# Graph network layer: edge aggregation, grouped attention, dense layers and normalization

A Trainium2 kernel in Tile, and a series of changes to it. Each change is traced through the code, then its result is given.

The edges are taken in 128 blocks of 1024: gathers fill `xs`, PE multiplies transposed edge attributes by `we` into `pe` tiles, DVE adds the two, and the Scalar engine applies `Relu`. One-hot matmuls sum the messages in `pw`, and `edge_place` spreads the sums over a window of nodes in `l2` and adds them to `xT`. Generators for 16 chunks of 512 nodes, interleaved by `Work`, carry out attention within groups of 32 nodes and the dense layers with `bank()` and `bank2()` tiles. The PE order is stated by `tc.manual_schedule` for all of this, the DVE and Activation orders until `b` reaches `NV`, and Tile places the semaphores and grants the slots. A branch under `tc.If(wide > 0)` processes the edges by a general loop.

## The inputs

The reference program's inputs, by name, type and shape:

~~~text
x: float32 [8192, 256]
src: int32 [131072]
dst: int32 [131072]
edge_attr_64: float32 [131072, 64]
L0_gnn_w_e: float32 [64, 256]
L0_gnn_b_e: float32 [256]
L0_gnn_w1: float32 [256, 256]
L0_gnn_b1: float32 [256]
L0_gnn_w2: float32 [256, 256]
L0_gnn_b2: float32 [256]
L0_gnn_bn1_g: float32 [256]
L0_gnn_bn1_b: float32 [256]
L0_gnn_in_w: float32 [768, 256]
L0_gnn_in_b: float32 [768]
L0_gnn_out_w: float32 [256, 256]
L0_gnn_out_b: float32 [256]
L0_gnn_bn2_g: float32 [256]
L0_gnn_bn2_b: float32 [256]
L0_gnn_m_w1: float32 [256, 512]
L0_gnn_m_b1: float32 [512]
L0_gnn_m_w2: float32 [512, 256]
L0_gnn_m_b2: float32 [256]
L0_gnn_bn3_g: float32 [256]
L0_gnn_bn3_b: float32 [256]
~~~

## The kernel

This version passes the check below. Parts that the changes do not touch are left out, as marked.

~~~python
from contextlib import ExitStack
import concourse.bass as bass
import concourse.tile as tile
from concourse import mybir
from concourse.bass import ds
from concourse.masks import make_identity
from concourse._compat import with_exitstack
FP = mybir.dt.float32
I32 = mybir.dt.int32
AF = mybir.ActivationFunctionType
ALU = mybir.AluOpType
AX = mybir.AxisListType
PSUM = bass.MemoryType.PSUM
DRAM = bass.MemoryType.DRAM
PE = mybir.EngineType.PE
P = 128
N, C, E, ED, H, NPG = 8192, 256, 131072, 64, 4, 32
DH = C // H
KC = C // P
BE = 1024
NB = E // BE
NH = 4
WN = P // NH
TJ = BE // NH // P
TB = NH * TJ
QR = 32
EQ = P // QR
NPB = N // NB
WB = 160
WL = 48
CH = 512
NCH = N // CH
BPC = NB // NCH
TN = CH // P
GT = P // NPG
NX = 20
ND = 2
NV = 24
TAIL = 104
SPLIT = 122
AGG_ROWS = N + 2 * P
AHEAD = 10.0
LATE = 12.0
TAIL_LATE = 9.9
TE = 1
RS = 1.0 / (1.0 + 1e-5) ** 0.5
LN_EPS = 1e-5
REST = -1.0
PAUSE = -2.0
def slack(b):
    p = min(max(0.5, b / NB), (b + 1) / NB) if b < NB // 2 else max(min(0.5, (b + 1) / NB), b / NB)
    return min(WL, -8 * (-(2 + 2 * WL * (p * (1 - p)) ** 0.5) // 8))
SLACK = [int(slack(b)) for b in range(NB)]
def first_node(b):
    return b * NPB - SLACK[b]
def window(b):
    return NPB + 2 * SLACK[b]
VECS = ["b1", "b2", "bn1_g", "bn1_b", "in_b", "out_b", "bn2_g", "bn2_b", "m_b1", "m_b2", "bn3_g", "bn3_b"]
@with_exitstack
def gnn_kernel(ctx: ExitStack, tc: tile.TileContext, x, src, dst, edge_attr, w, out):
    nc = tc.nc
    const = ctx.enter_context(tc.tile_pool(name="const", bufs=1))
    dram = ctx.enter_context(tc.tile_pool(name="dram", bufs=1, space=DRAM))
    srcd = const.tile([P, ND * NH, TJ], I32, name="srcd")
    for b in range(ND):
        for m in range(EQ):
            (nc.sync, nc.scalar)[m % 2].dma_start(
                srcd[m * QR : (m + 1) * QR, b * NH : (b + 1) * NH, :],
                src[b * BE : (b + 1) * BE].rearrange("(g j r m) -> m r g j", j=TJ, r=QR, m=EQ)[m],
            )
    ident = const.tile([P, P], FP, name="ident")
    make_identity(nc, ident)
    iota_n = const.tile([P, WB], FP, name="iota_n")
    nc.gpsimd.iota(iota_n, pattern=[[1, WB]], base=0, channel_multiplier=0, allow_small_or_imprecise_dtypes=True)
    iota_p = const.tile([P, 1], FP, name="iota_p")
    nc.gpsimd.iota(iota_p, pattern=[[0, 1]], base=0, channel_multiplier=1, allow_small_or_imprecise_dtypes=True)
    eps_t = const.tile([P, 1], FP, name="eps_t")
    nc.vector.memset(eps_t, LN_EPS)
    sel = const.tile([P, P], FP, name="sel")
    nc.vector.memset(sel, 0.0)
    for h in range(2):
        nc.vector.memset(sel[h * ED : h * ED + 1, :], 1.0)
    xb = dram.tile([N, C], FP, name="xb")
    agg = dram.tile([AGG_ROWS, C], FP, name="agg")
    srci = const.tile([P, NB, TB], I32, name="srci")
    rel = const.tile([P, NB, TB], FP, name="rel")
    wrow = const.tile([P, NB], FP, name="wrow")
    width = const.tile([1, 1], I32, name="width")
    we = const.tile([P, C], FP, name="we")
    be = const.tile([P, C], FP, name="be")
    w1 = const.tile([P, KC, C], FP, name="w1")
    w2 = const.tile([P, KC, C], FP, name="w2")
    mw1 = const.tile([P, KC, 2 * C], FP, name="mw1")
    mw2 = const.tile([P, 2 * KC, C], FP, name="mw2")
    inT = const.tile([P, KC, 3 * C], FP, name="inT")
    outT = const.tile([P, KC, C], FP, name="outT")
    nrows = sum(w[v].shape[0] // P for v in VECS)
    vec = const.tile([P, nrows], FP, name="vec")
# ... lines 99 to 104 left out
    def v_(name, i=0, n=1):
        return vec[:, col[name][0] + i : col[name][0] + i + n]
    bd = const.tile([P, TN, H, GT, NPG], FP, name="bd")
    s1 = const.tile([P, KC], FP, name="s1")
    s2 = const.tile([P, KC], FP, name="s2")
    s3 = const.tile([P, KC], FP, name="s3")
    s12 = const.tile([P, KC], FP, name="s12")
    cA = const.tile([P, KC], FP, name="cA")
    c3 = const.tile([P, KC], FP, name="c3")
    diag = const.tile([P, KC, P], FP, name="diag")
    c3row = const.tile([P, C], FP, name="c3row")
    fast = ExitStack()
    epool = fast.enter_context(tc.tile_pool(name="edge", bufs=1))
    npool = fast.enter_context(tc.tile_pool(name="node", bufs=1))
    pps = fast.enter_context(tc.tile_pool(name="fast_ps", bufs=1, space=PSUM))
    def bank():
        return pps.tile([P, CH], FP, name="at", tag="at", bufs=3)
    def bank2():
        return pps.tile([P, 2, CH], FP, name="pe", tag="pe", bufs=2)
    xs_of, fetches, marks, mark_at = {}, [], [], [0.0, 0]
    def matmul(ps, *args, **kw):
        ins = nc.tensor.matmul(ps, *args, **kw).ins
        if marks and marks[-1][1] is ps.tensor:
            marks.pop()
        marks.append([mark_at[0], ps.tensor, ins])
    def begin(t, spread=0.0):
        new = marks[mark_at[1] :]
        for i, mark in enumerate(new):
            mark[0] += spread * (i + 1) / len(new)
        mark_at[:] = [t, len(marks)]
    def hold_fetches():
        i = 0
        for n, fetch in enumerate(fetches):
            if n:
                tc.add_manual_dep(
# ... lines 140 to 144 left out
            if i:
                tc.add_manual_dep(
# ... lines 147 to 149 left out
    def gather(b):
        xs = epool.tile([P, NH, TJ, C], FP, name="xs", tag="xs", bufs=4)
        for h in range(NH):
            for j in range(TJ):
                idx = srcd[:, b * NH + h, j : j + 1] if b < ND else srci[:, b, h * TJ + j : h * TJ + j + 1]
                fetches.append(
# ... lines 156 to 164 left out
    def load_edges(b):
        ea = ea_of[b] = epool.tile([P, QR + NH * EQ * ED], FP, name="ea", tag="ea", bufs=2)
        for j in range(TJ):
            for i in range(ED // QR):
                p0, c0 = j * ED + i * QR, (1 - i) * QR
                nc.sync.dma_start(
                    ea[p0 : p0 + QR, c0 : c0 + NH * EQ * ED].rearrange("r (g d) -> r g d", g=NH),
                    edge_attr[b * BE : (b + 1) * BE, :].rearrange("(g j r m) d -> j r g (m d)", j=TJ, r=QR, m=EQ)[j],
                )
# ... lines 174 to 176 left out
    def between():
        for do in spots:
            do()
    def edge_transpose(b):
        ea = ea_of.pop(b)
        eaT = eaT_of[b] = epool.tile([P, NH * EQ, QR], FP, name="eaT", tag="eaT", bufs=2)
        nc.vector.transpose(eaT, ea[:, QR:].rearrange("p (g d) -> p g d", d=ED)[:, :, :QR])
    pe_of, msg_of, oh_of, pw_of, newest = {}, {}, {}, {}, {}
    def edge_products(b, pairs=range(0, NH, 2)):
        eaT = eaT_of[b].rearrange("p (h m) r -> p h (m r)", h=NH)
        for h in pairs:
            pe = bank2().rearrange("p i (u c) -> p i u c", u=2)
            half = [slice(i * ED, (i + 1) * ED) for i in range(2)]
            if b < NX:
                for i, rows in enumerate(half):
                    matmul(
                        pe[:, i], sel[rows, :], be[rows, None, :].to_broadcast([ED, 2, C]), start=True, stop=False, skip_group_check=True
                    )
            for u in range(2):
                for i, rows in enumerate(half):
                    matmul(
                        pe[:, i, u, :], eaT[rows, h + u], we[rows, :], start=(b >= NX), stop=True, skip_group_check=True
                    )
            pe_of[b, h] = pe
    def next_edges(b):
        if b < NB:
            edge_transpose(b)
        if b + 2 < NB:
            load_edges(b + 2)
    def edge_messages(b, pairs=range(0, NH, 2), of_pair=range(2)):
        xs = xs_of[b]
        if b not in msg_of:
            msg_of[b] = epool.tile([P, NH, TJ, C], FP, name="msg", tag="msg", bufs=3)
        msg = msg_of[b]
        n = 2 if b < NB - 1 else 1
        for h in pairs:
            pe = pe_of[b, h]
            for u in of_pair[::n]:
                hs = slice(h + u, h + u + n)
                for js in [slice(0, TJ)] if n == 2 or h + u < NH - 1 else [slice(j, j + 1) for j in range(TJ)]:
                    nc.vector.tensor_add(
                        msg[:, hs, js].rearrange("p u i c -> p i u c"), pe[:, js, u : u + n, :],
                        xs[:, hs, js].rearrange("p u i c -> p i u c"),
                    )
                    nc.scalar.activation(msg[:, hs, js], msg[:, hs, js], AF.Relu)
        between()
    def edge_hot(b):
        oh = oh_of[b] = epool.tile([P, TB, WN], FP, name="oh", tag="oh", bufs=2)
        for t0 in range(0, TB, TB // 2):
            ts = slice(t0, t0 + TB // 2)
            nc.vector.tensor_tensor(
                oh[:, ts],
                iota_n[:, None, :WN].to_broadcast([P, TB // 2, WN]),
                rel[:, b, ts, None].to_broadcast([P, TB // 2, WN]),
                ALU.is_equal,
            )
    def group_sums(pw, i, b, turns):
        for h, j in turns:
            matmul(
                pw[h * WN : (h + 1) * WN, i, :], oh_of[b][:, h * TJ + j, :], msg_of[b][:, h, j, :],
                start=(j == 0), stop=(j == TJ - 1), skip_group_check=True,
            )
    def some_sums(b, turns):
        if b not in pw_of:
            pw_of[b] = pps.tile([P, 2, C], FP, name="pw", tag="pw", bufs=1)
        group_sums(pw_of[b], 0, b, turns)
    def pair_sums(i, blocks):
        if not i:
            pw_of[blocks[0]] = pps.tile([P, 2, C], FP, name="pw", tag="pw", bufs=1)
        group_sums(pw_of[blocks[0]], i, blocks[i], [(h, j) for j in range(TJ) for h in range(NH)])
    def edge_sums(blocks):
        n = len(blocks)
        pw = pw_of.pop(blocks[0], None)
        if pw is None:
            pw = pps.tile([P, 2, C], FP, name="pw", tag="pw", bufs=1)
            for i, b in enumerate(blocks):
                group_sums(pw, i, b, [(h, j) for j in range(TJ) for h in range(NH)])
        ws = epool.tile([P, 2, C], FP, name="ws", tag="ws", bufs=2)
        newest["ws"] = nc.scalar.copy(ws[:, :n], pw[:, :n]).ins
        oh2 = epool.tile([P, 2, WB], FP, name="oh2", tag="oh2")
        for i, b in enumerate(blocks):
            wn = window(b)
            nc.vector.tensor_scalar(oh2[:, i, :wn], iota_n[:, :wn], wrow[:, b : b + 1], None, ALU.is_equal)
        return blocks, ws, oh2
    def edge_place(blocks, ws, oh2):
        l2 = pps.tile([P, KC, C], FP, name="l2", tag="pw", bufs=1)
        last = len(blocks) - 1
        n = first_node(blocks[0])
        for i, b in enumerate(blocks):
            at, wn = first_node(b) - n, window(b)
            for k in range(KC):
                matmul(
                    l2[:, k, at : at + wn], ws[:, i, k * P : (k + 1) * P], oh2[:, i, :wn],
                    start=(i == 0 and k == 0), stop=(i == last), skip_group_check=True,
                )
        end = max(first_node(b) + window(b) for b in blocks)
        for c in range(max(n, 0) // CH, (min(end, N) - 1) // CH + 1):
            assert chunk[c]["v"]
            a, z = max(n, c * CH), min(end, (c + 1) * CH)
            xT = chunk[c]["xT"][:, :, a - c * CH : z - c * CH]
            newest["xT"] = nc.vector.tensor_add(xT, l2[:, :, a - n : z - n], xT).ins
    chunk = [{} for _ in range(NCH)]
    stated = [True]
    def load_nodes(n0, st, pool):
        xn = st["xn"] = pool.tile([P, TN, C], FP, name="xn", tag="xn", bufs=4)
        nc.sync.dma_start(xn, x[ds(n0, CH), :].rearrange("(t p) c -> p t c", p=P))
    with tc.tile_pool(name="setup", bufs=1) as sp:
        srci_r = npool.tile([P, BE], I32, name="srci_r", tag="y")
        nc.sync.dma_start(srci_r, src.rearrange("(s e) -> s e", s=NB))
        load_edges(0)
        dsti_r = npool.tile([P, BE], I32, name="dsti_r", tag="h1")
        for h in range(2):
            nc.sync.dma_start(we[h * ED : (h + 1) * ED, :], w["w_e"])
        load_edges(1)
        nc.sync.dma_start(be, w["b_e"][None, :].to_broadcast([P, C]))
        nc.sync.dma_start(dsti_r, dst.rearrange("(s e) -> s e", s=NB))
        in_r = npool.tile([P, 3 * KC, C], FP, name="in_r", tag="m1")
        out_r = npool.tile([P, KC, C], FP, name="out_r", tag="vn")
        vec_r = npool.tile([nrows, P], FP, name="vec_r", tag="pr")
# ... lines 296 to 302 left out
        srcf = npool.tile([P, NH * TJ, EQ, QR], FP, name="srcf", tag="zT")
# ... lines 304 to 315 left out
        nc.vector.memset(bd, 0.0)
        def turned(rows, cols, no):
            for o in range(no):
                ps = bank()[:, : KC * P].rearrange("p (k n) -> p k n", k=KC)
                for k in range(KC):
                    nc.tensor.transpose(ps[:, k, :], rows[:, o, k * P : (k + 1) * P], ident)
                nc.scalar.copy(cols[:, :, o * P : (o + 1) * P], ps)
# ... lines 323 to 329 left out
        t1 = sp.tile([P, KC], FP, name="t1")
        t2 = sp.tile([P, KC], FP, name="t2")
# ... lines 332 to 336 left out
        t3 = sp.tile([P, KC], FP, name="t3")
# ... lines 338 to 340 left out
        dstf = npool.tile([P, NH * TJ, EQ, QR], FP, name="dstf", tag="oT")
        nc.vector.tensor_copy(dstf, dsti_r.rearrange("s (t r m) -> s t m r", r=QR, m=EQ))
        dst3 = dstf.rearrange("s (h j) m r -> s h (j m r)", j=TJ)
        lo = sp.tile([P, NH], FP, name="lo")
        hi = sp.tile([P, NH], FP, name="hi")
# ... lines 346 to 354 left out
        base = sp.tile([P, 1], FP, name="base")
        top = sp.tile([P, 1], FP, name="top")
        wide_by = sp.tile([P, 1], FP, name="wide_by")
# ... lines 358 to 368 left out
        over = sp.tile([P, 3, NH], FP, name="over")
# ... lines 370 to 374 left out
        worst = sp.tile([P, 1], FP, name="worst")
        nc.vector.tensor_reduce(worst, over.rearrange("p a h -> p (a h)"), AX.X, ALU.max)
        lo2 = npool.tile([P, NH, WN], FP, name="lo2", tag="qk")
        nc.vector.tensor_copy(lo2, lo[:, :, None].to_broadcast([P, NH, WN]))
        iota_w = sp.tile([P, 1], FP, name="iota_w")
        nc.vector.tensor_copy(iota_w, iota_p)
        for h in range(1, NH):
            step = sp.tile([P, 1], FP, name="step", tag="step", bufs=2)
# ... lines 383 to 388 left out
        widthf = sp.tile([1, 1], FP, name="widthf")
# ... lines 390 to 392 left out
    def attention_front(n0, st, pool, bank):
# ... lines 394 to 397 left out
        xT = st["xT"] = pool.tile([P, KC, CH], FP, name="xT", tag="xT", bufs=4)
        hA = st["hA"] = pool.tile([P, KC, CH], FP, name="hA", tag="hA", bufs=4)
# ... lines 400 to 408 left out
        qk = st["qk"] = pool.tile([P, 2 * KC, CH], FP, name="qk", tag="qk")
        for o in range(2 * KC):
            ps = bank()
            for k in range(KC):
                matmul(
                    ps, inT[:, k, o * P : (o + 1) * P], xT[:, k, :], start=(k == 0), stop=(k == KC - 1)
                )
            nc.scalar.activation(qk[:, o, :], ps, AF.Identity, bias=v_("in_b", o))
            st["front"] = o == 2 * KC - 1
            yield 1.7
    def attention_back(st, pool, bank, bank2):
        xT, hA, qk = st["xT"], st["hA"], st["qk"]
        vn = pool.tile([P, TN, C], FP, name="vn", tag="vn")
        for t0 in range(0, TN, 2):
            ps = bank()
            for t in range(t0, t0 + 2):
                for k in range(KC):
# ... lines 426 to 432 left out
            nc.vector.tensor_copy(vn[:, t0 : t0 + 2, :].rearrange("p t c -> p (t c)"), ps)
            st["v"] = t0 + 2 == TN
            yield 1.7
        pr = pool.tile([P, TN, H, NPG], FP, name="pr", tag="pr")
        for hh in range(H // 2):
            two = bank2()
            for t in range(TN):
                for s in range(2):
                    a = t * P
                    matmul(
                        two[:, s, a : a + P],
                        qk[s * DH : (s + 1) * DH, hh, a : a + P],
                        qk[s * DH : (s + 1) * DH, KC + hh, a : a + P],
                        start=True,
                        stop=True,
                    )
            two4 = two.rearrange("p s (t k) -> p s t k", t=TN)
            for g in range(GT):
                q = slice(g * NPG, (g + 1) * NPG)
                nc.scalar.copy(pr[q, :, 2 * hh : 2 * hh + 2, :].rearrange("p t s k -> p s t k"), two4[q, :, :, q])
        st["scores"] = True
        yield 1.8
        prf = pr.rearrange("p t h k -> p (t h k)")
        pr3 = pr.rearrange("p t h k -> p (t h) k")
        mx = pool.tile([P, TN * H], FP, name="mx", tag="mx")
        nc.vector.tensor_reduce(mx, pr3, AX.X, ALU.max)
        parts = [slice(a, a + H) for a in range(0, TN * H, H)]
        for q in parts:
            nc.vector.tensor_sub(pr3[:, q], pr3[:, q], mx[:, q, None].to_broadcast([P, H, NPG]))
        nc.scalar.activation(prf, prf, AF.Exp, scale=1.0 / DH**0.5)
        yield PAUSE if stated[0] else 0.0
        sm = pool.tile([P, TN * H], FP, name="sm", tag="sm")
        nc.vector.tensor_reduce(sm, pr3, AX.X, ALU.add)
        nc.vector.reciprocal(sm, sm)
        for q in parts:
            nc.vector.tensor_mul(pr3[:, q], pr3[:, q], sm[:, q, None].to_broadcast([P, H, NPG]))
        for g in range(GT):
            q = slice(g * NPG, (g + 1) * NPG)
            nc.vector.transpose(bd[q, :, :, g, :].rearrange("p t h q -> p (t h) q"), pr3[q])
        yield REST
        oT = pool.tile([P, KC, CH], FP, name="oT", tag="oT")
        for k in range(KC):
            ps = bank()
            for t in range(TN):
                for s in range(2):
                    h = 2 * k + s
                    matmul(
                        ps[s * DH : (s + 1) * DH, t * P : (t + 1) * P],
                        vn[:, t, h * DH : (h + 1) * DH],
                        bd[:, t, h].rearrange("p g q -> p (g q)"),
                        start=True,
                        stop=True,
                    )
            nc.scalar.activation(oT[:, k, :], ps, AF.Identity, bias=v_("in_b", 2 * KC + k))
        yield 1.8
        for o in range(KC):
            ps = bank()
            for k in range(KC):
                matmul(
# ... lines 492 to 498 left out
    def dense(n0, st, pool, bank, a=0, z=CH, own=("h1", "m1", "zT", "y", "")):
# ... lines 500 to 506 left out
        def layer(wt, nk, o, act):
            ps = bank()[:, :w]
            for k in range(nk):
                matmul(
                    ps, wt[:, k, o * P : (o + 1) * P], act[:, k, :], start=(k == 0), stop=(k == nk - 1)
                )
            return ps
        h1 = pool.tile([P, KC, w], FP, name="h1", tag=own[0])
# ... lines 515 to 522 left out
        m1 = pool.tile([P, 2 * KC, w], FP, name="m1", tag=own[1])
# ... lines 524 to 526 left out
        zT = pool.tile([P, KC, w], FP, name="zT", tag=own[2])
# ... lines 528 to 531 left out
        y = pool.tile([P, nt, C], FP, name="y", tag=own[3])
        st6 = pool.tile([P, TN, 6], FP, name="st", tag="st" + own[4])
        mv = pool.tile([P, TN, 2], FP, name="mv", tag="mv" + own[4])
# ... lines 535 to 552 left out
        rstd = pool.tile([P, TN], FP, name="rstd", tag="rstd" + own[4])
# ... lines 554 to 569 left out
    def dense_rows(n0, st, pool, bank, a, own=("h1", "m1", "zT", "y", ""), ahead=False):
# ... lines 571 to 573 left out
        y = pool.tile([P, C], FP, name="y", tag=own[3])
        st6 = pool.tile([P, 6], FP, name="st", tag="st" + own[4])
        mv = pool.tile([P, 2], FP, name="mv", tag="mv" + own[4])
        rstd = pool.tile([P, 1], FP, name="rstd", tag="rstd" + own[4])
        xc = pool.tile([P, C], FP, name="xc", tag=own[2])
        nc.vector.tensor_add(xc, st["xn"][:, a // P, :], c3row)
        def sum_of_x():
            ps = bank()[:, :C]
            nc.tensor.matmul(ps, ident, xc, start=True, stop=False, skip_group_check=True)
            return ps
        def layer(wt, nk, outs, act):
            ps = [bank()[:, :P] for _ in outs]
            for k in range(nk):
                for i, o in enumerate(outs):
                    nc.tensor.matmul(
                        ps[i], wt[:, k, o * P : (o + 1) * P], act[:, k, :], start=(k == 0), stop=(k == nk - 1)
                    )
            return zip(outs, ps)
# ... lines 592 to 594 left out
        h1 = pool.tile([P, KC, P], FP, name="h1", tag=own[0])
# ... lines 596 to 604 left out
        m1 = pool.tile([P, 2 * KC, P], FP, name="m1", tag=own[1])
# ... lines 606 to 633 left out
    steps = [[("m1", 0, 2), ("y", 2, 1)], [("h1", 3, 1), ("zT", 4, 1)], [("m1", 5, 2), ("y", 7, 1)],
             [("h1", 8, 1), ("zT", 9, 1)], [("m1", 10, 2), ("y", 12, 1)], [("h1", 13, 1), ("zT", 14, 1)],
             [("y", 15, 1)]]
    def rows(ap, c, n):
        return ap[c * CH : (c + n) * CH, :].rearrange("(p t) c -> p t c", p=P)
    def copy_load(i):
        for tag, c, n in steps[i] if i < len(steps) else []:
            xp = xp_of[c] = npool.tile([P, n * TN, C], FP, name="xp", tag=tag)
            nc.sync.dma_start(xp, rows(x, c, n))
    def copy_stream(i):
        for _, c, n in steps[i] if 0 <= i < len(steps) else []:
            xp = xp_of[c]
            for r in range(n * TN):
                nc.vector.tensor_add(xp[:, r, :], xp[:, r, :], be)
                if r == n * TN - 1:
                    nc.sync.dma_start(rows(xb, c, n), xp)
                    xp_of.pop(c)
                yield
    copying = [iter(())]
    def copy_some(n=1):
        for _ in range(n):
            next(copying[0], None)
    class Work:
        def __init__(self, n):
            self.streams = [[] for _ in range(n)]
            self.rest, self.turn, self.owed = [0] * n, 0, 0.0
            self.at, self.placed_at = [0.0] * n, 0.0
        def add(self, stream, ready, gen):
            self.streams[stream].append((ready, gen))
        def may(self, i):
            s = self.streams[i]
            return s and not self.rest[i] and s[0][0]()
        def run(self, us):
            self.owed += us
            n = len(self.streams)
            self.rest = [max(r - 1, 0) for r in self.rest]
            while self.owed > 0:
                turns = [i % n for i in range(self.turn, self.turn + n)]
                i = next((i for i in turns if self.may(i)), None)
                if i is None:
                    break
                t = next(self.streams[i][0][1], None)
                if t is None:
                    self.streams[i].pop(0)
                elif t in (REST, PAUSE):
                    self.rest[i] = 2 if t == REST else 1
                else:
                    self.owed -= t
                    self.turn = (i + 1) % n
                    if t > 0:
                        between()
            self.owed = min(self.owed, 2.0)
        def step(self, t, until):
            n = len(self.streams)
            for i in [k % n for k in range(self.turn, self.turn + n)]:
                while self.streams[i] and self.streams[i][0][0]() and t >= self.at[i]:
                    d = next(self.streams[i][0][1], None)
                    if d is None:
                        self.streams[i].pop(0)
                        self.at[i] = max(self.at[i], self.placed_at)
                    elif d == REST:
                        self.at[i] = t + 6.0
                    elif d > 0:
                        t += d
                        self.at[i], self.turn = t + 0.5, (i + 1) % n
                        return t
            later = [a for a, q in zip(self.at, self.streams) if q and q[0][0]() and a > t]
            return min([until, *later])
        def finish(self):
            while any(self.streams):
                self.run(1e9)
    DENSE, FRONT, BACK, DENSE2 = range(4)
    work = Work(4)
    PER = 4.9
    PER_X = 4.2
    OTHER = ("vn", "qk", "oT", "pr", "o")
    placed = -1
    with tc.manual_schedule(engines={PE}):
        def last_of(c, z=CH):
            return max(b for b in range(NB) if first_node(b) < c * CH + z)
        def summed(c, z=CH):
            last = last_of(c, z)
            return lambda: placed >= last and chunk[c].get("done") and not xp_of and b > 2
        for c in range(NCH):
            st, before, same = chunk[c], chunk[c - 1], chunk[c - 4]
            front = attention_front(c * CH, st, npool, bank)
            if c < 2:
                next(front)
            work.add(
                FRONT,
                lambda c=c, b=before, s=same: (c < 1 or b.get("scores"))
                and (c < 4 or s.get("dense")),
                front,
            )
            work.add(BACK, lambda s=st: s.get("front"), attention_back(st, npool, bank, bank2))
            if c < NCH - 2:
                work.add(DENSE, summed(c), dense(c * CH, st, npool, bank))
        def banks_of_last():
            one = bank2()
            yield one[:, 0]
            yield bank()
            yield bank()
            two = bank2()
            yield bank()
            yield two[:, 0]
            yield two[:, 1]
            yield one[:, 1]
            yield bank()
            yield bank()
        last_banks = banks_of_last()
        for i, c, a, z in (
            (DENSE2, NCH - 2, 0, CH // 2), (DENSE, NCH - 2, CH // 2, CH), (DENSE2, NCH - 1, 0, P),
            (DENSE, NCH - 1, P, 2 * P), (DENSE2, NCH - 1, 2 * P, 3 * P), (DENSE, NCH - 1, 3 * P, CH),
        ):
            own = [OTHER] if i == DENSE2 else []
            if c < NCH - 1:
                d = dense(c * CH, chunk[c], npool, bank, a, z, *own)
            elif z < CH:
                d = dense_rows(c * CH, chunk[c], npool, bank, a, *own)
            else:
                d = last_part = dense_rows(c * CH, chunk[c], npool, lambda: next(last_banks), a, ahead=True)
            ready = summed(c, z)
            if i == DENSE2:
                ready = lambda r=ready: r() and chunk[NCH - 1].get("done")
            work.add(i, ready, d)
        spots.append(copy_some)
        early = ExitStack()
        early.enter_context(tc.manual_schedule(engines={mybir.EngineType.DVE, mybir.EngineType.Activation}))
        sums, waiting = None, []
        b = 0
        while b < TAIL:
            if b == NV:
                early.close()
                stated[0] = False
            blocks, per = range(b, b + 2), 2 * (PER_X if b < NX else PER)
            begin(10.035 * b + max(LATE, min(22.0 + (b > 8) * 3, 46.0 - b)), 20.07)
            copying[0] = copy_stream(b // 2 - 1)
            for i in blocks:
                if i + 2 < NB:
                    gather(i + 2)
# ... lines 774 to 776 left out
            if b == 12:
                ps = bank()[:, : 2 * C].rearrange("p (i c) -> p i c", i=2)
                for i, cols in enumerate((s3, c3)):
                    for k in range(KC):
                        nc.tensor.transpose(
                            ps[:, i, k * P : (k + 1) * P], cols[:, k : k + 1].to_broadcast([P, P]), ident
                        )
                nc.vector.tensor_mul(mw2, mw2, ps[:, 0, None, :].to_broadcast([P, 2 * KC, C]))
                nc.vector.tensor_copy(c3row, ps[:, 1, :])
                for k in range(KC):
                    nc.vector.tensor_scalar(diag[:, k], ident, s3[:, k : k + 1], None, ALU.mult)
            if stated[0]:
                for h in range(0, NH, 2) if b else ():
                    edge_products(b, (h,))
                    edge_messages(b, (h,))
                if waiting:
                    pair_sums(0, waiting)
                if b:
                    next_edges(b + 2)
                if waiting:
                    pair_sums(1, waiting)
                    sums = edge_sums(waiting)
                waiting = list(blocks)
                edge_hot(b)
                edge_products(b + 1)
                edge_messages(b + 1)
                next_edges(b + 3)
                copy_some(2)
                work.run(0.3 * per)
                edge_hot(b + 1)
                copy_some(2)
                copy_load(b // 2)
                if sums:
                    edge_place(*sums)
                    placed, sums = sums[0][-1], None
                for share in (0.1, 0.4, 0.2):
                    work.run(share * per)
            else:
                pair_sums(0, waiting)
                edge_products(b)
                pair_sums(1, waiting)
                sums = edge_sums(waiting)
                waiting = list(blocks)
                edge_messages(b)
                next_edges(b + 2)
                work.run(0.35 * per)
                edge_hot(b + 1)
                work.run(0.05 * per)
                edge_products(b + 1)
                work.run(0.12 * per)
                edge_messages(b + 1)
                edge_place(*sums)
                placed, sums = sums[0][-1], None
                next_edges(b + 3)
                work.run(0.03 * per)
                edge_hot(b)
                work.run(0.45 * per)
            copy_some(4 * TN)
            b += 2
        came = [8.7 + 10.035 * (i + 1) for i in range(NB)]
        t, l, s = came[b - 2] + 20, b - 2, b - 2
        p, m = [b, 0], [b, 0]
        added = dict((i, came[i] + 2.0) for i in range(b))
        half, summed_at, bank_free = {}, {}, t
        last_sums = [(h, j) for h in range(NH) for j in range(TJ)]
        work.at = [t] * len(work.streams)
        begin(0.0, 20.07)
        def onward(at):
            last = 0 if at[0] < SPLIT else NH - 1 if at is m and at[0] == NB - 1 else 1
            at[:] = [at[0] + 1, 0] if at[1] == last else [at[0], at[1] + 1]
        while l < NB:
            begin(t - TAIL_LATE)
            times = [1e9] * 4
            if l < s:
                times[0] = summed_at[l] + (1.1 if l < SPLIT else 0.7)
            elif s < m[0]:
                times[1] = max(added[s] + 1.2, bank_free)
                if s == NB - 1:
                    times[1] = max(came[s] + (0.9 if s in pw_of else -0.6), bank_free)
            if p[0] < min(SPLIT, NB):
                if m[0] == p[0]:
                    times[2] = added[p[0] - 1]
            elif p[0] < NB and (p[0] - 1, p[1]) < tuple(m):
                times[2] = half.get((p[0] - 1, p[1]), added[p[0] - 1])
            if (m[0], m[1] // 2 if m[0] == NB - 1 else m[1]) < tuple(p):
                times[3] = came[m[0]]
                if m[0] == NB - 1:
                    times[3] -= 2.5 * (NH - 1 - m[1]) + 0.7
                elif m[0] >= SPLIT and not m[1]:
                    times[3] -= 2.5
            if t >= times[0]:
                edge_place(*sums)
                placed = l
                t += 0.75 if l < SPLIT else 0.6
                bank_free = work.placed_at = t + 0.7
                l += 1
            elif t >= times[1]:
                if s < NB - 1:
                    sums = edge_sums([s])
                    summed_at[s] = t = t + 1.2
                    s += 1
                elif s not in pw_of:
                    some_sums(s, last_sums[:-1])
                    t += 0.8
# ... lines 881 to 918 left out
    with tc.If(wide > 0):
        with tc.tile_pool(name="gen", bufs=1) as pool, tc.tile_pool(name="gen_ps", bufs=1, space=PSUM) as ps_pool:
            iota_g = pool.tile([P, P], FP, name="iota_g")
            nc.vector.tensor_copy(iota_g, iota_n[:, :P])
            before = pool.tile([P, P], FP, name="before")
            nc.vector.tensor_scalar(before, iota_g, iota_p, None, ALU.is_lt)
            spare = pool.tile([P, 1], FP, name="spare")
            nc.vector.tensor_scalar(spare, iota_p, float(AGG_ROWS - P), None, ALU.add)
            zeros = pool.tile([P, C], FP, name="zeros")
# ... lines 928 to 931 left out
            with tc.For_i(0, E, P * TE) as e0:
                ea = pool.tile([P, TE, ED], FP, name="gea")
                nc.sync.dma_start(ea, edge_attr[ds(e0, P * TE), :].rearrange("(p j) d -> p j d", j=TE))
                si = pool.tile([P, TE], I32, name="gsi")
                nc.sync.dma_start(si, src[ds(e0, P * TE)].rearrange("(p j) -> p j", j=TE))
                di = pool.tile([P, TE], I32, name="gdi")
                nc.sync.dma_start(di, dst[ds(e0, P * TE)].rearrange("(p j) -> p j", j=TE))
                df = pool.tile([P, TE], FP, name="gdf")
                nc.vector.tensor_copy(df, di)
                xs = pool.tile([P, TE, C], FP, name="gxs")
# ... lines 942 to 948 left out
                for j in range(TE):
                    tp = ps_pool.tile([ED, P], FP, name="gtp", bufs=1)
                    nc.tensor.transpose(tp, ea[:, j, :], ident)
                    et = pool.tile([ED, P], FP, name="get", bufs=2)
                    nc.scalar.copy(et, tp)
                    pe = ps_pool.tile([P, C], FP, name="gpe", bufs=2)
                    nc.tensor.matmul(pe, et, we[:ED, :], start=True, stop=True)
                    msg = pool.tile([P, C], FP, name="gmsg", bufs=2)
# ... lines 957 to 959 left out
                    pt = ps_pool.tile([P, P], FP, name="gpt", bufs=1)
                    nc.tensor.transpose(pt, d.to_broadcast([P, P]), ident)
                    same = pool.tile([P, P], FP, name="gsame", bufs=2)
                    nc.vector.tensor_scalar(same, pt, d, None, ALU.is_equal)
                    pw = ps_pool.tile([P, C], FP, name="gpw", bufs=2)
                    nc.tensor.matmul(pw, same, msg, start=True, stop=True)
                    ws = pool.tile([P, C], FP, name="gws", bufs=2)
                    nc.vector.tensor_copy(ws, pw)
                    dup = pool.tile([P, 4], FP, name="gdup", bufs=2)
                    scr = pool.tile([P, P], FP, name="gscr", bufs=2)
# ... lines 970 to 975 left out
                    wi = pool.tile([P, 1], I32, name="gwi", bufs=2)
# ... lines 977 to 984 left out
        with tc.tile_pool(name="gfin", bufs=1) as pool, tc.tile_pool(name="gfin_ps", bufs=1, space=PSUM) as ps_pool:
            def gbank():
                return ps_pool.tile([P, CH], FP, name="gat", tag="gat", bufs=4)
            def gbank2():
                return ps_pool.tile([P, 2, CH], FP, name="gat2", tag="gat2", bufs=2)
            with tc.For_i(0, N, CH) as n0:
# ... lines 991 to 995 left out
                tn = pool.tile([P, TN, C], FP, name="tn")
# ... lines 997 to 1004 left out
_WEIGHTS = ["w_e", "b_e", "w1", "b1", "w2", "b2", "bn1_g", "bn1_b", "in_w", "in_b", "out_w", "out_b",
            "bn2_g", "bn2_b", "m_w1", "m_b1", "m_w2", "m_b2", "bn3_g", "bn3_b"]
_INS = ["x", "src", "dst", "edge_attr_64"] + [f"L0_gnn_{n}" for n in _WEIGHTS]
def kernel(**inputs):
# ... lines 1009 to 1013 left out
    for name in _INS:
        a = _np.ascontiguousarray(inputs[name])
        arrays[f"in_{name}_dram"] = a
        args[name] = nc.dram_tensor(
            f"in_{name}_dram", a.shape, mybir.dt.from_np(a.dtype), kind="ExternalInput"
        ).ap()
    out = nc.dram_tensor("out_0_dram", (N, C), FP, kind="ExternalOutput").ap()
# ... lines 1021 to 1028 left out
~~~

## The check

Each version is built for the chip and then run in the instruction-level simulator with its race detector on. The run must end, and the outputs must be finite and agree with the reference within bounds. A version can fail by a data race (a PSUM bank conflict among them), a semaphore race, a deadlock, NaN or inf, wrong values, a read of memory that it has not written, or a refusal by the build. The simulator fills memory that was never written with NaN and refuses most reads of bytes that still belong to an earlier tile. Tile gives a tile its slot at its first write; tiles of one tag take their slots in the order in which the code first writes them, while other ready work may be reordered; a deadlock over slots is found when the kernel is built.

## Change 1, to the kernel above

This one passes the check and is taken as given; a later change starts from it.

~~~diff
--- before.py
+++ after.py
@@ -35,7 +35,7 @@
 GT = P // NPG
 NX = 20
 ND = 2
-NV = 24
+NV = 26
 TAIL = 104
 SPLIT = 122
 AGG_ROWS = N + 2 * P
@@ -240,10 +240,6 @@
         if b not in pw_of:
             pw_of[b] = pps.tile([P, 2, C], FP, name="pw", tag="pw", bufs=1)
         group_sums(pw_of[b], 0, b, turns)
-    def pair_sums(i, blocks):
-        if not i:
-            pw_of[blocks[0]] = pps.tile([P, 2, C], FP, name="pw", tag="pw", bufs=1)
-        group_sums(pw_of[blocks[0]], i, blocks[i], [(h, j) for j in range(TJ) for h in range(NH)])
     def edge_sums(blocks):
         n = len(blocks)
         pw = pw_of.pop(blocks[0], None)
@@ -702,9 +698,9 @@
         def finish(self):
             while any(self.streams):
                 self.run(1e9)
-    DENSE, FRONT, BACK, DENSE2 = range(4)
+    BACK, FRONT, DENSE, DENSE2 = range(4)
     work = Work(4)
-    PER = 4.9
+    PER = 5.1
     PER_X = 4.2
     OTHER = ("vn", "qk", "oT", "pr", "o")
     placed = -1
@@ -766,7 +762,7 @@
                 early.close()
                 stated[0] = False
             blocks, per = range(b, b + 2), 2 * (PER_X if b < NX else PER)
-            begin(10.035 * b + max(LATE, min(22.0 + (b > 8) * 3, 46.0 - b)), 20.07)
+            begin(10.035 * b + max(LATE, min(22.0 + (b > 8) * 4, 46.0 - b)), 20.07)
             copying[0] = copy_stream(b // 2 - 1)
             for i in blocks:
                 if i + 2 < NB:
@@ -785,55 +781,35 @@
                 nc.vector.tensor_copy(c3row, ps[:, 1, :])
                 for k in range(KC):
                     nc.vector.tensor_scalar(diag[:, k], ident, s3[:, k : k + 1], None, ALU.mult)
-            if stated[0]:
-                for h in range(0, NH, 2) if b else ():
-                    edge_products(b, (h,))
-                    edge_messages(b, (h,))
-                if waiting:
-                    pair_sums(0, waiting)
-                if b:
-                    next_edges(b + 2)
-                if waiting:
-                    pair_sums(1, waiting)
-                    sums = edge_sums(waiting)
-                waiting = list(blocks)
-                edge_hot(b)
-                edge_products(b + 1)
-                edge_messages(b + 1)
-                next_edges(b + 3)
-                copy_some(2)
-                work.run(0.3 * per)
-                edge_hot(b + 1)
-                copy_some(2)
-                copy_load(b // 2)
-                if sums:
-                    edge_place(*sums)
-                    placed, sums = sums[0][-1], None
-                for share in (0.1, 0.4, 0.2):
-                    work.run(share * per)
-            else:
-                pair_sums(0, waiting)
+            if b:
                 edge_products(b)
-                pair_sums(1, waiting)
-                sums = edge_sums(waiting)
-                waiting = list(blocks)
                 edge_messages(b)
                 next_edges(b + 2)
+            if waiting:
+                sums = edge_sums(waiting)
+            waiting = list(blocks)
+            if not stated[0]:
                 work.run(0.35 * per)
-                edge_hot(b + 1)
-                work.run(0.05 * per)
-                edge_products(b + 1)
-                work.run(0.12 * per)
-                edge_messages(b + 1)
+            edge_products(b + 1)
+            edge_messages(b + 1)
+            next_edges(b + 3)
+            if stated[0]:
+                for i in blocks:
+                    edge_hot(i)
+                    copy_some(2)
+            work.run((0.3 if stated[0] else 0.1) * per)
+            copy_load(b // 2)
+            if sums:
                 edge_place(*sums)
                 placed, sums = sums[0][-1], None
-                next_edges(b + 3)
-                work.run(0.03 * per)
-                edge_hot(b)
-                work.run(0.45 * per)
+            work.run(0.2 * per)
+            if not stated[0]:
+                for i in blocks:
+                    edge_hot(i)
+            work.run((0.5 if stated[0] else 0.35) * per)
             copy_some(4 * TN)
             b += 2
-        came = [8.7 + 10.035 * (i + 1) for i in range(NB)]
+        came = [7.9 + 10.035 * (i + 1) for i in range(NB)]
         t, l, s = came[b - 2] + 20, b - 2, b - 2
         p, m = [b, 0], [b, 0]
         added = dict((i, came[i] + 2.0) for i in range(b))
@@ -848,7 +824,7 @@
             begin(t - TAIL_LATE)
             times = [1e9] * 4
             if l < s:
-                times[0] = summed_at[l] + (1.1 if l < SPLIT else 0.7)
+                times[0] = summed_at[l] + (1.5 if l < SPLIT else 0.7)
             elif s < m[0]:
                 times[1] = max(added[s] + 1.2, bank_free)
                 if s == NB - 1:
~~~

## Change 2, on top of change 1

This one passes the check and is taken as given; some later changes start from it.

~~~diff
--- before.py
+++ after.py
@@ -41,7 +41,7 @@
 AGG_ROWS = N + 2 * P
 AHEAD = 10.0
 LATE = 12.0
-TAIL_LATE = 9.9
+TAIL_LATE = 10.6
 TE = 1
 RS = 1.0 / (1.0 + 1e-5) ** 0.5
 LN_EPS = 1e-5
@@ -430,31 +430,29 @@
             st["v"] = t0 + 2 == TN
             yield 1.7
         pr = pool.tile([P, TN, H, NPG], FP, name="pr", tag="pr")
-        for hh in range(H // 2):
-            two = bank2()
-            for t in range(TN):
-                for s in range(2):
-                    a = t * P
-                    matmul(
-                        two[:, s, a : a + P],
-                        qk[s * DH : (s + 1) * DH, hh, a : a + P],
-                        qk[s * DH : (s + 1) * DH, KC + hh, a : a + P],
-                        start=True,
-                        stop=True,
-                    )
-            two4 = two.rearrange("p s (t k) -> p s t k", t=TN)
-            for g in range(GT):
-                q = slice(g * NPG, (g + 1) * NPG)
-                nc.scalar.copy(pr[q, :, 2 * hh : 2 * hh + 2, :].rearrange("p t s k -> p s t k"), two4[q, :, :, q])
+        HH = H // 2
+        scs = [bank()[:, : TN * HH * NPG].rearrange("p (t h k) -> p t h k", t=TN, h=HH) for _ in range(2)]
+        for t in range(TN):
+            for hh in range(HH):
+                for g in range(GT):
+                    q, n = slice(g * NPG, (g + 1) * NPG), slice(t * P + g * NPG, t * P + (g + 1) * NPG)
+                    for s in range(2):
+                        rows = slice(s * DH, (s + 1) * DH)
+                        matmul(
+                            scs[s][q, t, hh, :], qk[rows, hh, n], qk[rows, KC + hh, n],
+                            start=True, stop=True, skip_group_check=True,
+                        )
         st["scores"] = True
         yield 1.8
         prf = pr.rearrange("p t h k -> p (t h k)")
         pr3 = pr.rearrange("p t h k -> p (t h) k")
-        mx = pool.tile([P, TN * H], FP, name="mx", tag="mx")
-        nc.vector.tensor_reduce(mx, pr3, AX.X, ALU.max)
+        mx = pool.tile([P, 2, TN, HH], FP, name="mx", tag="mx")
+        prs = pr.rearrange("p t (h s) k -> p s t h k", s=2)
+        for s in range(2):
+            nc.vector.tensor_reduce(mx[:, s].rearrange("p t h -> p (t h)"), scs[s].rearrange("p t h k -> p (t h) k"), AX.X, ALU.max)
+        for s in range(2):
+            nc.vector.tensor_sub(prs[:, s], scs[s], mx[:, s, :, :, None].to_broadcast([P, TN, HH, NPG]))
         parts = [slice(a, a + H) for a in range(0, TN * H, H)]
-        for q in parts:
-            nc.vector.tensor_sub(pr3[:, q], pr3[:, q], mx[:, q, None].to_broadcast([P, H, NPG]))
         nc.scalar.activation(prf, prf, AF.Exp, scale=1.0 / DH**0.5)
         yield PAUSE if stated[0] else 0.0
         sm = pool.tile([P, TN * H], FP, name="sm", tag="sm")
~~~

## Change 3, to the kernel above

~~~diff
--- before.py
+++ after.py
@@ -118,7 +118,7 @@
     npool = fast.enter_context(tc.tile_pool(name="node", bufs=1))
     pps = fast.enter_context(tc.tile_pool(name="fast_ps", bufs=1, space=PSUM))
     def bank():
-        return pps.tile([P, CH], FP, name="at", tag="at", bufs=3)
+        return pps.tile([P, CH], FP, name="at", tag="at", bufs=4)
     def bank2():
         return pps.tile([P, 2, CH], FP, name="pe", tag="pe", bufs=2)
     xs_of, fetches, marks, mark_at = {}, [], [], [0.0, 0]
@@ -238,17 +238,17 @@
             )
     def some_sums(b, turns):
         if b not in pw_of:
-            pw_of[b] = pps.tile([P, 2, C], FP, name="pw", tag="pw", bufs=1)
+            pw_of[b] = pps.tile([P, 2, C], FP, name="pw", tag="at", bufs=4)
         group_sums(pw_of[b], 0, b, turns)
     def pair_sums(i, blocks):
         if not i:
-            pw_of[blocks[0]] = pps.tile([P, 2, C], FP, name="pw", tag="pw", bufs=1)
+            pw_of[blocks[0]] = pps.tile([P, 2, C], FP, name="pw", tag="at", bufs=4)
         group_sums(pw_of[blocks[0]], i, blocks[i], [(h, j) for j in range(TJ) for h in range(NH)])
     def edge_sums(blocks):
         n = len(blocks)
         pw = pw_of.pop(blocks[0], None)
         if pw is None:
-            pw = pps.tile([P, 2, C], FP, name="pw", tag="pw", bufs=1)
+            pw = pps.tile([P, 2, C], FP, name="pw", tag="at", bufs=4)
             for i, b in enumerate(blocks):
                 group_sums(pw, i, b, [(h, j) for j in range(TJ) for h in range(NH)])
         ws = epool.tile([P, 2, C], FP, name="ws", tag="ws", bufs=2)
@@ -259,7 +259,7 @@
             nc.vector.tensor_scalar(oh2[:, i, :wn], iota_n[:, :wn], wrow[:, b : b + 1], None, ALU.is_equal)
         return blocks, ws, oh2
     def edge_place(blocks, ws, oh2):
-        l2 = pps.tile([P, KC, C], FP, name="l2", tag="pw", bufs=1)
+        l2 = pps.tile([P, KC, C], FP, name="l2", tag="at", bufs=4)
         last = len(blocks) - 1
         n = first_node(blocks[0])
         for i, b in enumerate(blocks):
~~~

The `pw` tag is retired: `pw` and `l2` now take slots of tag `at`, which goes from three buffers to four. Two things are to be checked: whether the PE order lets every `at` tile get a slot while `pw` is held from `pair_sums` or `some_sums` to its copy into `ws`, and whether the `start` flags of `group_sums` and `edge_place` suit banks previously written by other work.

Each `bank()`, `pw` and `l2` tile is first written by a PE instruction, and `tc.manual_schedule(engines={PE})` fixes these in code order, save the `bank()` tiles of the setup before it, such as those of `turned`. Under separate tags a new `bank()` tile meets at most two unreleased `at` tiles and one `pw` or `l2`; a new `pw` or `l2` meets at most three `at` tiles and none of its own. Either way at most three are held, a fourth slot is free, and every order the kernel above admits stays admitted. `pw` still goes free at `nc.scalar.copy(ws[:, :n], pw[:, :n])`. The banks come to 4 + 2 * 2 = 8.

Each `pw` or `l2` fills one 2 KiB bank. In `group_sums`, `start=(j == 0)` opens quadrant `h`, and the `i = 1` sums begin after the `i = 0` sums. In `edge_place` the first matmul writes 128 partitions; the Trainium skill (PSUM — Partial Sum Buffer) states that its start clears the written-bits of the whole bank on the quadrants written. Later matmuls overwrite clear columns and add where windows overlap, so old contents enter no sum.

Verdict: it passes the check.

Result: the version passed the check.

## Change 4, on top of change 2

~~~diff
--- before.py
+++ after.py
@@ -446,13 +446,11 @@
         yield 1.8
         prf = pr.rearrange("p t h k -> p (t h k)")
         pr3 = pr.rearrange("p t h k -> p (t h) k")
-        mx = pool.tile([P, 2, TN, HH], FP, name="mx", tag="mx")
-        prs = pr.rearrange("p t (h s) k -> p s t h k", s=2)
-        for s in range(2):
-            nc.vector.tensor_reduce(mx[:, s].rearrange("p t h -> p (t h)"), scs[s].rearrange("p t h k -> p (t h) k"), AX.X, ALU.max)
-        for s in range(2):
-            nc.vector.tensor_sub(prs[:, s], scs[s], mx[:, s, :, :, None].to_broadcast([P, TN, HH, NPG]))
+        mx = pool.tile([P, TN * H], FP, name="mx", tag="mx")
+        nc.vector.tensor_reduce(mx, pr3, AX.X, ALU.max)
         parts = [slice(a, a + H) for a in range(0, TN * H, H)]
+        for q in parts:
+            nc.vector.tensor_sub(pr3[:, q], pr3[:, q], mx[:, q, None].to_broadcast([P, H, NPG]))
         nc.scalar.activation(prf, prf, AF.Exp, scale=1.0 / DH**0.5)
         yield PAUSE if stated[0] else 0.0
         sm = pool.tile([P, TN * H], FP, name="sm", tag="sm")
~~~

In `attention_back` the maximum and the subtraction work on `pr3` in place again, while the score matmuls still write the two `scs` tiles. Two things are to be checked: whether every element of `pr` holds this chunk's scores before `tensor_reduce` reads `pr3`, and whether the two `scs` tiles release their `at` slots in time for the next `bank()` tiles.

In the version it starts from, `pr` is first written by `nc.vector.tensor_sub(prs[:, s], scs[s], ...)`, which carries the scores out of PSUM. The diff deletes those calls. The score matmuls write `scs[s][q, t, hh, :]` only, so the first access to `pr` after its `pool.tile` call is the read in `nc.vector.tensor_reduce(mx, pr3, AX.X, ALU.max)`. The in-place `tensor_sub` that first writes `pr` stands behind that read.

Tag `pr` of pool `node` has one buffer, and an earlier tile of it is `vec_r`, allocated in the setup with `tag="pr"`. Tile gives `pr` its slot only at its first write. When the first chunk reads its 4 * 4 * 32 * 4 = 2048 bytes per partition, bytes there still belong to `vec_r`, and the simulator refuses the read. A chip would compute its softmax over whatever the slot holds.

The `scs` tiles are used by their matmuls alone, so their two `at` slots go free once these finish. No slot is short; the scores are simply dropped.

Verdict: it reads memory that it has not written, or goes out of bounds.

Result: the version read memory that it had not written, or went out of bounds.

~~~text
RuntimeError: Attempt to read data for sbuf tensor pr_675 (id: 97) accessed memory that's potentially conflicting with
  - vec_r_189 (line 291, id: 42)
~~~

## Change 5, on top of change 2

~~~diff
--- before.py
+++ after.py
@@ -430,29 +430,26 @@
             st["v"] = t0 + 2 == TN
             yield 1.7
         pr = pool.tile([P, TN, H, NPG], FP, name="pr", tag="pr")
-        HH = H // 2
-        scs = [bank()[:, : TN * HH * NPG].rearrange("p (t h k) -> p t h k", t=TN, h=HH) for _ in range(2)]
+        sc = bank().rearrange("p (t h k) -> p t h k", t=TN, h=H)
         for t in range(TN):
-            for hh in range(HH):
+            for hh in range(H // 2):
                 for g in range(GT):
                     q, n = slice(g * NPG, (g + 1) * NPG), slice(t * P + g * NPG, t * P + (g + 1) * NPG)
                     for s in range(2):
                         rows = slice(s * DH, (s + 1) * DH)
                         matmul(
-                            scs[s][q, t, hh, :], qk[rows, hh, n], qk[rows, KC + hh, n],
+                            sc[q, t, 2 * hh + s, :], qk[rows, hh, n], qk[rows, KC + hh, n],
                             start=True, stop=True, skip_group_check=True,
                         )
         st["scores"] = True
         yield 1.8
         prf = pr.rearrange("p t h k -> p (t h k)")
         pr3 = pr.rearrange("p t h k -> p (t h) k")
-        mx = pool.tile([P, 2, TN, HH], FP, name="mx", tag="mx")
-        prs = pr.rearrange("p t (h s) k -> p s t h k", s=2)
-        for s in range(2):
-            nc.vector.tensor_reduce(mx[:, s].rearrange("p t h -> p (t h)"), scs[s].rearrange("p t h k -> p (t h) k"), AX.X, ALU.max)
-        for s in range(2):
-            nc.vector.tensor_sub(prs[:, s], scs[s], mx[:, s, :, :, None].to_broadcast([P, TN, HH, NPG]))
+        mx = pool.tile([P, TN * H], FP, name="mx", tag="mx")
+        nc.vector.tensor_reduce(mx, pr3, AX.X, ALU.max)
         parts = [slice(a, a + H) for a in range(0, TN * H, H)]
+        for q in parts:
+            nc.vector.tensor_sub(pr3[:, q], pr3[:, q], mx[:, q, None].to_broadcast([P, H, NPG]))
         nc.scalar.activation(prf, prf, AF.Exp, scale=1.0 / DH**0.5)
         yield PAUSE if stated[0] else 0.0
         sm = pool.tile([P, TN * H], FP, name="sm", tag="sm")
~~~

The score blocks of both row halves now go into one `bank()` tile `sc`, and the maximum and subtraction work on `pr3` in place. Two things are to be checked: whether `pr` holds the scores before `tensor_reduce` reads `pr3`, and whether matmuls from the two row halves `s` may write the same bank and partitions of `sc` without disturbing each other.

The score matmuls write only `sc`, and the next access to `pr` is the read in `nc.vector.tensor_reduce(mx, pr3, AX.X, ALU.max)`; the in-place `tensor_sub` comes after it. `pr` therefore holds no scores there, a fault of its own. It is met second: the matmuls are emitted before `yield 1.8`, the reduce after it and, in the stated DVE order, behind the chunk's `vn` copies.

`sc` has 4 * 4 * 32 = 512 fp32 columns, exactly one bank. For each `g`, `for s in range(2)` emits two matmuls back to back, with operands on partitions 0 to 63 and 64 to 127, hence in different row tiles. Both write partitions `q`, 32 columns each, side by side, and nothing waits between them.

Issue order does not separate them: the Trainium skill (TensorE: Matmul & The Clock Gate) has matmuls of distinct row groups run concurrently. The Trainium skill (PSUM — Partial Sum Buffer) states that two such writes into one bank and quadrant collide, with an error from four columns up. The first pair already races.

Verdict: it fails with a data race.

Result: the version failed with a data race.

~~~text
PsumBankConflict: PSUM bank conflict (core 0): PE WRITE(at_676) and the earlier PE WRITE(at_676) both use PSUM bank 0, partitions 0-31, and nothing orders them: the earlier instruction is PE instruction #132 and engine PE is only synchronized with PE instructions through #99. PSUM collision: two Tensor Engine matmuls from different row tiles (stationary operands at SBUF partitions 0 and 64, tiling mode 64x32) write the same PSUM bank quadrant (partitions 0-31 and 0-31) without ordering. The PE array runs different row tiles of one tiling mode concurrently; on trn2 this is NRT error 1004 (PSUM_COLLISION) at 4 or more fp32 columns per matmul and silently wrong sums at 1-2 columns. Order the two with a semaphore wait, or put them on different banks. (neuron-cc's scheduler fences such pairs, in a pass concourse does not run; Tile serializes the accesses to each PSUM bank.)
[cut]
~~~
